# A change to a kernel

A Trainium2 kernel in raw Bass. Each change is traced through the code before it is run; then its result is given, and at the end why.

## The inputs

From the reference program:

~~~python
kernel_name = 'mk_gnn_preln_d4_gnn_r8_c2b613'
~~~

The reference program's inputs, by name, type and shape:

~~~text
x: float32 [1250, 512]
src: int32 [20000]
dst: int32 [20000]
edge_type_2: int32 [20000]
edge_weight: float32 [20000]
node_vec: float32 [1250]
L0_gnn_basis1: float32 [30, 512, 512]
L0_gnn_att1: float32 [2, 30]
L0_gnn_gate_w1: float32 [2, 512, 1]
L0_gnn_root1: float32 [512, 512]
L0_gnn_bias1: float32 [512]
L0_gnn_basis2: float32 [30, 512, 512]
L0_gnn_att2: float32 [2, 30]
L0_gnn_gate_w2: float32 [2, 512, 1]
L0_gnn_root2: float32 [512, 512]
L0_gnn_bias2: float32 [512]
L1_gnn_W0_1: float32 [512, 512]
L1_gnn_W1_1: float32 [512, 512]
L1_gnn_b1: float32 [512]
L1_gnn_W0_2: float32 [512, 512]
L1_gnn_W1_2: float32 [512, 512]
L1_gnn_b2: float32 [512]
L2_gnn_Ws_self: float32 [3, 512, 512]
L2_gnn_Ws_neigh: float32 [3, 512, 512]
L2_gnn_bs: float32 [3, 512]
L3_gnn_W: float32 [4, 512, 128]
L3_gnn_a: float32 [4, 256]
~~~

## The kernel

This version passes the check below. Parts that the changes do not touch are left out, as marked.

~~~python
from contextlib import ExitStack
import numpy as np
import concourse.bass as bass
from concourse import mybir
F32 = mybir.dt.float32
BF16 = mybir.dt.bfloat16
I32 = mybir.dt.int32
ALU = mybir.AluOpType
ACT = mybir.ActivationFunctionType
AX = mybir.AxisListType
NODES, H, EDGES, HEADS, LAT = 1250, 512, 20000, 4, 128
P = 125
NT = NODES // P
KT = H // 128
EC = EDGES // P
BUCKETS = NT * NT
CAP = 256
SLOTS = BUCKETS * CAP
CHUNKS = SLOTS // 128
BASES = 30
LN_EPS = 1e-5
NEG = -3.0e38
SLOPE = 0.2
RGCN0, RGCN1, CONV0, CONV1, SAGE0, SAGE1, SAGE2, GAT = range(8)
LAYERS = [RGCN0, RGCN1, CONV0, CONV1, SAGE0, SAGE1, SAGE2]
def is_rgcn(l):
    return l in (RGCN0, RGCN1)
def is_conv(l):
    return l in (CONV0, CONV1)
def is_sage(l):
    return l in (SAGE0, SAGE1, SAGE2)
def act_groups(l):
    return 3 if is_rgcn(l) else 1
def vec_groups(l):
    return 0 if l == GAT else 1
def build(nc, a, out):
    ctx = ExitStack()
    with ctx:
        def sb(name, shape, dt=F32):
            return ctx.enter_context(nc.sbuf_tensor(name, shape, dt))
        def sem(name):
            return ctx.enter_context(nc.semaphore(name))
        def scratch(name, shape, dt):
            return nc.dram_tensor(name, shape, dt, kind="Internal").ap()
# ... lines 45 to 55 left out
        adj = big[:, 0:12500].bitcast(BF16).rearrange("p (r k n) -> p r k n", r=2, k=NT)
        selfs = big[:, 12500:].rearrange("p (t f) -> p t f", t=NT)
        zr = sb("zr", [128, 15360])
# ... lines 59 to 71 left out
        bias = sb("bias", [128, 2, H])
        work = sb("work", [128, 8, H])
# ... lines 74 to 113 left out
        ps = ctx.enter_context(nc.psum_tensor("ps", [128, 8, 512], F32))
# ... lines 115 to 137 left out
        total_in = sem("total_in")
# ... lines 139 to 179 left out
        deg_mm = sem("deg_mm")
        deg_out = sem("deg_out")
        gat_in = sem("gat_in")
        a_in = sem("a_in")
        score_w_ready = sem("score_w_ready")
        score_mm = sem("score_mm")
        score_row = sem("score_row")
        top_ready = sem("top_ready")
        top_transposed = sem("top_transposed")
        top_row = sem("top_row")
        rows_stored = sem("rows_stored")
        adrow_in = sem("adrow_in")
        headrow_in = [sem(f"headrow_in{n}") for n in range(2)]
        typed_in = sem("typed_in")
        x3_in = sem("x3_in")
        pos_ready = sem("pos_ready")
        neg_ready = sem("neg_ready")
        below = sem("below")
        expd = sem("expd")
        attn = sem("attn")
        attn_used = sem("attn_used")
        head_out = sem("head_out")
        stored = sem("stored")
        gat_typed = sem("gat_typed")
        work_flat = work[:, :, :].rearrange("p a b -> p (a b)")
        h_flat = h_all[:, :, :].rearrange("p a b -> p (a b)")
        wts_flat = wts[:, :, :, :].rearrange("p r k f -> p (r k f)")
        def pair_hot(m):
            def view(flat, floats):
                return flat[:, floats].bitcast(BF16).rearrange("p (v c j) -> p v c j", c=128, j=4)
            if m % 3 < 2:
                hots = view(work_flat, slice(1536 * (m % 3), 1536 * (m % 3 + 1)))
                return [hots[:, v] for v in range(6)], hots[:, 0:2], hots[:, 2:6]
            nodes = view(h_flat, slice(8 * H, 9 * H))
            coefs = view(work_flat, slice(3072, 4096))
            return [nodes[:, v] for v in range(2)] + [coefs[:, v] for v in range(4)], nodes, coefs
        def slab(n):
            return big[0:P, 5 * NODES + NODES * (n % 4):5 * NODES + NODES * (n % 4 + 1)]
        bucket = rk[0:P, 1600:1760]
        first_diag = rk[0:P, 1760:1760 + P]
        same_tile = rk[0:P, 1888:1888 + P]
        later_tile = zr[0:P, 6400:6400 + P]
        drops = zr[0:P, 6528:6528 + EC]
        tails = zr[0:P, 6688:6688 + NT]
        starts = zr[0:P, 6698:6698 + NT]
        faults = zr[0:P, 6708:6708 + 4]
        skipped = zr[:, 6712:6713]
        rank = rk[0:P, 2016:2176]
        high = rk[0:P, 2176:2336]
        first_stats = rk[0:P, 2336:2336 + 6 * NT].rearrange("p (t v) -> p t v", v=6)
        first_mv = rk[0:P, 2396:2396 + 4 * NT].rearrange("p (t v) -> p t v", v=4)
        hh = zr[:, 0:NT * HEADS * (LAT + 1)].rearrange("p (t h f) -> p t h f", t=NT, h=HEADS)
        z0 = NT * HEADS * (LAT + 1)
        ad_rows = zr[:, z0:z0 + 4 * NODES].rearrange("p (h c) -> p h c", h=HEADS)
        neg_t = zr[:, z0 + 4 * NODES:z0 + 6 * NODES].rearrange("p (n c) -> p n c", n=2)
        attn_t = zr[:, z0 + 6 * NODES:z0 + 8 * NODES].rearrange("p (n c) -> p n c", n=2)
        hT_gat = zr[:, 10360:10360 + H * NT * P // 128].rearrange("p (t k c) -> p t k c", t=NT, k=KT)
        type1_in = zr[0:P, 7680:7680 + 5 * NODES].bitcast(BF16).rearrange("p (k n) -> p k n", k=NT)
        pos_t = h_flat[:, 0:3 * NODES].rearrange("p (n c) -> p n c", n=3)
        total_row = h_flat[0:P, 3 * NODES:4 * NODES]
        head_rows = wts_flat[:, 0:4 * NODES].rearrange("p (n v c) -> p n v c", n=2, v=2)
        top_rows = wts_flat[0:2 * NT, 4 * NODES:4 * NODES + 2 * P].rearrange("p (n c) -> p n c", n=2)
        score_rows = wts[0:8, 1].rearrange("p k f -> p (k f)")[:, 0:NODES]
        neg_vec = work_flat[0:P, 8 * H - NODES:8 * H]
        max_t = edges[0:P, 0:NODES].rearrange("p (k c) -> p k c", k=NT)
        a_both = work[:, 0:2, :]
        rden = work[:, 4, 64:64 + NT]
        minus_slope_dst = work[:, 4, 128:128 + 4 * NT].rearrange("p (t v) -> p t v", v=4)
        minus_dst = work[:, 4, 192:192 + 4 * NT].rearrange("p (t v) -> p t v", v=4)
        score = work[:, 4, 256:256 + 8 * NT].rearrange("p (t v) -> p t v", v=8)
        top = work[:, 4, 336:336 + 4 * NT].rearrange("p (h t) -> p h t", h=HEADS)
        score2 = work[:, 5, 0:8 * NT].rearrange("p (h v t) -> p h v t", h=HEADS, v=2)
        def hT_tile(g):
            return hT[:, g % 2] if g < NT * GAT else hT_gat[:, g - NT * GAT]
        TOP_ROWS_AT = 3
        def vector_neg(i):
            return i >= (HEADS - 2) * NT and i % 2 == 1
        def top_bank(h):
            return 3 if h in (1, 2) else 7
        block = ctx.enter_context(nc.Block())
        def overflowed(eng):
            eng.wait_ge(overflow_ready, 1)
            return eng.value_load(overflow[0:1, 0:1], min_val=0, max_val=1)
        def rest_tiles_before(l):
            return NT * sum(not is_conv(m) for m in range(l))
        def rest_before(l):
            n = NT * sum(2 if is_rgcn(m) else 1 if is_sage(m) else 0 for m in range(l))
            return n + (NT if l > SAGE0 else 0)
        def rows(ap2d, t):
            return ap2d[t * P:(t + 1) * P, :]
        def z_before(l, kind):
            return NT * sum(kind(m) for m in range(l))
        def agg_before(l):
            return NT * l
        def splits_before(l):
            return NT * sum(2 if is_rgcn(m) else 1 if is_sage(m) else 0 for m in range(l))
        def loads_before(l):
            return sum(4 if is_rgcn(m) or m == GAT else 3 for m in range(l))
        def wait_tiles(eng, n):
            if n <= NT * GAT:
                eng.wait_ge(zvec_mm, n)
            else:
                eng.wait_ge(zact_mm, z_before(GAT, act_groups) + n - NT * GAT)
        FIRST_BASIS2 = 12
        BEFORE_Z = 46
        NBAS = 2 * BASES
        EARLY = NBAS
        FIRST_STD = 18
        @block.sync
        def _(sp):
# ... lines 290 to 293 left out
            def load_basis2(n):
                b, kh = divmod(n, 2)
                buffers = 4 if n < EARLY else 2
                if n >= buffers:
                    sp.wait_ge(basis2_used, n - buffers + 1)
                sp.dma_start(early_ring[:, n % 4] if n < EARLY else basis2_ring[:, n % 2],
                             a["L0_gnn_basis2"][b].rearrange("(k p) f -> p k f", p=128)[:, 2 * kh:2 * kh + 2, :]
                             ).then_inc(basis2_in[n % 4], 16)
# ... lines 302 to 337 left out
            def load_rests(l, src):
                wait_tiles(sp, NT * (l + 1))
                rels = 2 if is_rgcn(l) else 1
                for n in range(NT * rels if l != SAGE0 else 2 * NT):
                    t, r = divmod(n % NT if l == SAGE0 else n, rels)
                    if rest_before(l) + n:
                        sp.wait_ge(rest_used, rest_before(l) + n)
                    sp.dma_start(rest_slab, src(r, t)).then_inc(rest_in, 16)
            def typed_rest(r, t):
                return typed_rest_d[:, r, :, t * P:(t + 1) * P]
            def count_rest(r, t):
                return count_rest_d[:, t, :].rearrange("p (k c) -> p k c", k=NT)
            sp.wait_ge(pair_typed, NT * NT // 2)
            sp.dma_start(typed_d, adj[0:P]).then_inc(typed_stored, 16)
            with sp.If(general != 0):
                load_rests(RGCN0, typed_rest)
            for n in range(EARLY, NBAS):
                load_basis2(n)
            with sp.If(general != 0):
                load_rests(RGCN1, typed_rest)
            for l in (CONV0, CONV1):
                for t in range(NT):
                    n = (l - CONV0) * NT + t
                    if n == 0:
                        sp.wait_ge(agg_mm, agg_before(CONV0))
                        sp.wait_ge(typed_stored, 16)
                        sp.dma_start(adj[0:P, 0], count_d).then_inc(count_in, 16)
                    if n >= 4:
                        sp.wait_ge(agg_mm, agg_before(CONV0) + n - 3)
                    sp.dma_start(slab(n), weight_d[t]).then_inc(slab_in[n % 4], 16)
            sp.dma_start(type1_in, typed_d[:, 1]).then_inc(typed_in, 16)
            sp.wait_ge(agg_mm, agg_before(SAGE0))
            sp.dma_start(adj[0:P, 1], typed_d[:, 0]).then_inc(typed_in, 16)
            with sp.If(general != 0):
                for l in (SAGE0, SAGE1, SAGE2):
                    load_rests(l, count_rest)
            sp.wait_ge(score_row, 1)
            sp.dma_start(rows_d[0], score_rows).then_inc(rows_stored, 16)
            sp.wait_ge(rows_stored, 16)
            for h in range(HEADS):
                sp.dma_start(ad_rows[:, h, :], rows_d[0, h].partition_broadcast(128)).then_inc(adrow_in, 16)
            def load_head_rows(h):
                sp.wait_ge(top_row, h + 1)
                sp.dma_start(rows_d[1].rearrange("(v h) (t c) -> h v t c", v=2, t=NT)[h], top_rows[:, h % 2, :]).then_inc(rows_stored, 16)
                sp.wait_ge(rows_stored, 16 * (h + 2))
                if h >= 2:
                    sp.wait_ge(expd, NT * (h - 1))
                for v in range(2):
                    sp.dma_start(head_rows[:, h % 2, v, :], rows_d[1, 4 * v + h].partition_broadcast(128)).then_inc(headrow_in[h % 2], 16)
            load_head_rows(0)
            load_head_rows(1)
            with sp.If(general != 0):
                for i in range(HEADS * NT):
                    if i >= 1:
                        sp.wait_ge(attn, i)
                    sp.dma_start(total_row, total_d[:, i % NT, :]).then_inc(total_in, 16)
                    if i % NT == TOP_ROWS_AT + 3 and 1 <= i // NT < HEADS - 1:
                        load_head_rows(i // NT + 1)
            with sp.Else():
                load_head_rows(2)
                load_head_rows(3)
            sp.wait_ge(head_out, HEADS)
            sp.dma_start(out.rearrange("(t p) f -> p t f", p=P), selfs[0:P]).then_inc(stored, 16)
            sp.wait_ge(stored, 16)
        @block.gpsimd
        def _(pool):
            pool.dma_start(att[:, 0, :], a["L0_gnn_att1"].rearrange("r b -> (r b)").partition_broadcast(128)).then_inc(att_in, 16)
            pool.dma_start(att[:, 1, :], a["L0_gnn_att2"].rearrange("r b -> (r b)").partition_broadcast(128)).then_inc(att_in, 16)
            pool.memset(ident[:, :], 0.0).then_inc(pool_step, 1)
            pool.memset(tri[:, :], 1.0).then_inc(pool_step, 1)
# ... lines 408 to 419 left out
            def load_layer(l):
                if is_rgcn(l):
                    s = str(l + 1)
                    pool.dma_start(wts[:, 2], a["L0_gnn_root" + s].rearrange("(k p) f -> p k f", p=128)).then_inc(weights_in, 16)
                    pool.dma_start(bias[:, l % 2], a["L0_gnn_bias" + s].partition_broadcast(128)).then_inc(weights_in, 16)
                    for r in range(2):
                        with nc.allow_non_contiguous_dma(reason="512 gate weights"):
                            pool.dma_start(gate_w[:, l % 2, :, r], a["L0_gnn_gate_w" + s][r].rearrange("(k p) o -> p (k o)", p=128)).then_inc(weights_in, 16)
                elif is_conv(l):
                    s = str(l - CONV0 + 1)
                    pool.dma_start(wts[:, 0], a["L1_gnn_W1_" + s].rearrange("(k p) f -> p k f", p=128)).then_inc(weights_in, 16)
                    pool.dma_start(wts[:, 2], a["L1_gnn_W0_" + s].rearrange("(k p) f -> p k f", p=128)).then_inc(weights_in, 16)
                    pool.dma_start(bias[:, l % 2], a["L1_gnn_b" + s].partition_broadcast(128)).then_inc(weights_in, 16)
                elif is_sage(l):
                    pool.dma_start(wts[:, 0], a["L2_gnn_Ws_neigh"][l - SAGE0].rearrange("(k p) f -> p k f", p=128)).then_inc(weights_in, 16)
                    pool.dma_start(wts[:, 2], a["L2_gnn_Ws_self"][l - SAGE0].rearrange("(k p) f -> p k f", p=128)).then_inc(weights_in, 16)
                    pool.dma_start(bias[:, l % 2], a["L2_gnn_bs"][l - SAGE0].partition_broadcast(128)).then_inc(weights_in, 16)
                else:
                    for hd in range(HEADS):
                        pool.dma_start(wts[:, 0, :, hd * LAT:(hd + 1) * LAT],
                                       a["L3_gnn_W"][hd].rearrange("(k p) f -> p k f", p=128)).then_inc(weights_in, 16)
            def load_x(q, src):
                if q >= 2:
                    pool.wait_ge(x_ready, q - 1)
                    pool.wait_ge(x_stored[q % 2], 16 * ((q - 2) // 2 + 1))
                pool.dma_start(xin[0:P, q % 2], src).then_inc(x_in[q % 2], 16)
# ... lines 446 to 450 left out
            for c in range(EC):
                pool.indirect_dma_start(table_d, bass.IndirectOffsetOnAxis(slot[:, c:c + 1], 0), rec[:, c, :], None,
                                        bounds_check=SLOTS - 1, oob_is_err=False).then_inc(scattered, 16)
            for l in LAYERS:
                wait_tiles(pool, NT * (l + 1))
                load_layer(l + 1)
                if l == SAGE2:
                    pool.wait_ge(split_done, splits_before(GAT))
                    for v in range(2):
                        pool.dma_start(a_both[:, v].rearrange("p (h f) -> p h f", h=HEADS),
                                       a["L3_gnn_a"][:, (1 - v) * LAT:(2 - v) * LAT].partition_broadcast(128)).then_inc(a_in, 16)
                if l in (RGCN1, CONV1, SAGE2):
# ... lines 463 to 466 left out
                    def load(t):
                        load_x(NT * blk + t, rows(a["x"] if blk == 0 else x_d[blk - 1], t))
                        if l == CONV1:
                            pool.dma_start(hin[0:P, t % 2], rows(hin_d, t)).then_inc(hin_in[t % 2], 16)
# ... lines 471 to 473 left out
                        q = NT * blk + t
                        pool.wait_ge(x_ready, q + 1)
                        pool.dma_start(rows(x_d[blk], t), xin[0:P, q % 2]).then_inc(x_stored[q % 2], 16)
                        if l == RGCN1:
                            pool.wait_ge(h_ready, NT * (l + 1) + t + 1)
                            pool.dma_start(rows(hin_d, t), h_all[0:P, t]).then_inc(hin_stored, 16)
                        if t + 2 < NT:
                            load(t + 2)
                    if l == RGCN1:
                        pool.wait_ge(hin_stored, 16 * NT)
            pool.wait_ge(x_stored[0], 16 * 15)
            pool.wait_ge(x_stored[1], 16 * 15)
            pool.dma_start(selfs[0:P], x_d[2].rearrange("(t p) f -> p t f", p=P)).then_inc(x3_in, 16)
            pool.wait_ge(agg_mm, agg_before(GAT))
            pool.memset(hh[:, :, :, LAT:LAT + 1], 1.0).then_inc(gat_in, 1)
        @block.tensor
        def _(pe):
            pe.wait_ge(const_ready, 6)
            def spread_firsts():
                pe.wait_ge(firsts_ready, 1)
                pe.matmul(ps[0:P, 4, 0:P], lhsT=ones_f[0:P, 0:P], rhs=first_diag, start=True, stop=True).then_inc(firsts_spread, 1)
            def carry_ranks():
                pe.wait_ge(tails_ready, 1)
                pe.matmul(ps[0:P, 5, 0:NT], lhsT=same_tile, rhs=tails, start=True, stop=True).then_inc(carry_ready, 1)
            def sum_faults():
                pe.wait_ge(faults_ready, 1)
                pe.matmul(ps[:, 4, 256:260], lhsT=ones_f[0:P, :], rhs=faults, start=True, stop=True).then_inc(faults_summed, 1)
            for n in range(NBAS):
                kh, b = divmod(n, BASES)
                if n == BASES:
                    pe.wait_ge(combined_out, 1)
# ... lines 505 to 517 left out
            def transpose_tile(l, t):
                g = NT * l + t
                pe.wait_ge(h_ready, g + 1)
                if g >= 2:
                    pe.wait_ge(hT_ready, g - 1)
                for k in range(KT):
                    last = pe.transpose(ps[:, g % 2, k * P:(k + 1) * P], h_all[0:P, t, k * 128:(k + 1) * 128], ident[0:P, 0:P])
                last.then_inc(transposed, 1)
            def product(bank, l, t, w):
                g = NT * l + t
                for k in range(KT):
                    last = pe.matmul(bank, lhsT=hT_tile(g)[:, k, :], rhs=w(k), start=(k == 0), stop=(k == KT - 1))
                return last
            def act_bank(q):
                if q >= 2:
                    pe.wait_ge(zact_out, q - 1)
                return ps[0:P, 2 + q % 2, :]
            def vec_bank(q):
                if q >= 2:
                    pe.wait_ge(zvec_out, q - 1)
                return ps[0:P, 4 + q % 2, :]
# ... lines 539 to 552 left out
            def weight_products(l):
# ... lines 554 to 565 left out
                for t in range(NT):
# ... lines 567 to 571 left out
                    if is_rgcn(l):
                        product(act_bank(qa)[:, 0:2], l, t, lambda k: gate_w[:, l % 2, k, :]).then_inc(zact_mm, 1)
                        for r in range(2):
                            product(act_bank(qa + 1 + r), l, t, lambda k: wts[:, r, k, :]).then_inc(zact_mm, 1)
                    else:
                        last = product(act_bank(qa), l, t, lambda k: wts[:, 0, k, :])
# ... lines 578 to 647 left out
            with pe.Else():
                with pe.Fori(0, NT) as qd:
                    with pe.Fori(0, NT // 2) as qp:
                        pe.wait_ge(pair_typed, 5 * qd + qp + 1)
                        for bb in range(2):
                            def chunk(c, first, last_one):
                                pe.wait_ge(chunk_hot, (10 * qd + 2 * qp + bb) * EC + c + 2)
                                for v, (left, right) in enumerate((((1, 0), (0,)), ((0, 5), (0,)), ((0, 0), (1,)), ((0, 0), (2, 3, 4)))):
                                    for rr in right:
                                        last = pe.matmul(ps[:, bb, v * P:(v + 1) * P], lhsT=onehots[0:P, left[0], left[1], :],
                                                         rhs=onehots[0:P, 0, rr, 0:P], start=first and v == 0,
                                                         stop=last_one, skip_group_check=True)
                                last.then_inc(chunk_used, 1)
                            chunk(0, True, False)
                            with pe.Fori(1, EC - 1) as c:
                                chunk(c, False, False)
                            chunk(EC - 1, False, True)
                pe.wait_ge(pair_typed, BUCKETS // 2 + 1)
            aggregate(RGCN0)
            for l in LAYERS[1:]:
                weight_products(l)
                if l == SAGE0:
                    pe.wait_ge(count_in, 16)
                    pe.wait_ge(agg_out, agg_before(SAGE0))
                    for t in range(NT):
                        for k in range(NT):
                            last = pe.matmul(ps[0:P, 6, t:t + 1], lhsT=adj[0:P, 0, t, k * P:(k + 1) * P], rhs=ones_bf[0:P, 0:1],
                                             start=(k == 0), stop=(k == NT - 1))
                    last.then_inc(deg_mm, 1)
                    with pe.If(general != 0):
                        for t in range(NT):
                            pe.wait_ge(rest_in, 16 * (rest_before(l) + t + 1))
# ... lines 680 to 684 left out
            weight_products(GAT)
            def transpose_tops(h):
                pe.wait_ge(top_ready, h + 1)
                pe.transpose(ps[0:2 * NT, top_bank(h), 256:256 + P], score2[0:P, h].rearrange("p v t -> p (v t)"),
                             ident[0:P, 0:P]).then_inc(top_transposed, 1)
            pe.wait_ge(zact_out, z_before(GAT + 1, act_groups))
            transpose_tops(0)
            transpose_tops(1)
            pe.wait_ge(gat_in, 1)
            for h in range(HEADS):
                pe.wait_ge(top_row, max(2, h + 1))
                for k in range(NT):
                    if k == TOP_ROWS_AT and 1 <= h < HEADS - 1:
                        pe.wait_ge(head_out, h)
                        transpose_tops(h + 1)
                    pe.wait_ge(attn, h * NT + k + 1)
                    if k == 0 and h >= 2:
                        pe.wait_ge(head_out, h - 1)
                    for t in range(NT):
                        last = pe.matmul(ps[0:P, 4 * (h % 2) + t // 3, (t % 3) * (LAT + 1):(t % 3 + 1) * (LAT + 1)],
                                         lhsT=attn_t[0:P, (h * NT + k) % 2, t * P:(t + 1) * P], rhs=hh[0:P, k, h, :],
                                         start=(k == 0 and t % 3 == 0), stop=(k == NT - 1), skip_group_check=True)
                    last.then_inc(attn_used, 1)
        @block.scalar
        def _(act):
            act.wait_ge(const_ready, 6)
            act.wait_ge(att_in, 32)
            def copy_half(kh):
                act.wait_ge(basis_used, BASES * (kh + 1))
                for r in range(2):
                    last = act.activation(wts[:, r, 2 * kh:2 * kh + 2, :], ps[:, 2 * r:2 * r + 2, :], ACT.Copy)
                last.then_inc(combined_out, 1)
            def std(q):
                act.wait_ge(var_ready, q + 1)
                act.activation(mv[0:P, 2:3], mv[0:P, 1:2], ACT.Sqrt, bias=eps[0:P, :]).then_inc(std_ready, 1)
            for n in range(NBAS):
                b = n % BASES
# ... lines 722 to 725 left out
                if n == FIRST_STD:
                    act.wait_ge(first_var, 1)
                    act.activation(first_mv[:, :, 2], first_mv[:, :, 1], ACT.Sqrt, bias=eps[0:P, :]).then_inc(first_std, 1)
                for r in range(2):
                    last = act.activation(diag[:, 2 * (n % 2) + r, :], ident[:, :], ACT.Copy,
                                          scale=att[:, 0, r * BASES + b:r * BASES + b + 1])
                last.then_inc(diag_ready, 1)
            copy_half(1)
            def copy_hT(l, t):
                g = NT * l + t
                act.wait_ge(transposed, g + 1)
                if g >= 2 and l != GAT:
                    wait_tiles(act, g - 1)
                act.activation(hT_tile(g).rearrange("p k c -> p (k c)"), ps[:, g % 2, 0:KT * P], ACT.Copy).then_inc(hT_ready, 1)
            def empty_groups(l):
# ... lines 741 to 743 left out
                for t in range(NT):
# ... lines 745 to 752 left out
                    for r in range(2 if is_rgcn(l) else 1):
# ... lines 754 to 757 left out
                        elif l == GAT:
                            act.activation(hh[0:P, t, :, 0:LAT], bank.rearrange("p (h f) -> p h f", h=HEADS), ACT.Copy).then_inc(zact_out, 1)
                        else:
                            scale = gates[0:P, t % 2, r:r + 1] if is_rgcn(l) else 1.0
                            if s >= 2:
                                act.wait_ge(split_done, s - 1)
                            act.activation(zt[0:P, s % 2], bank, ACT.Copy, scale=scale)
                            act.activation(parts[0:P, r, 0, t, :], bank, ACT.Copy, scale=scale).then_inc(zact_out, 1)
                            s += 1
                        q += 1
# ... lines 768 to 771 left out
            def empty_pair(m):
                qd, qp = divmod(m, NT // 2)
                act.wait_ge(hot_used, m + 1)
                bank = 2 * m % 8
                def blk(v):
                    return ps[0:P, bank:bank + 2, v * P:(v + 1) * P]
                def typed(r):
                    return adj[0:P, r, qd, 2 * qp * P:2 * (qp + 1) * P].rearrange("p (n c) -> p n c", n=2)
                act.activation(typed(0), blk(0), ACT.Copy)
                act.activation(typed(1), blk(1), ACT.Copy, scale=-1.0).then_inc(pair_typed, 1)
                if qp == 0 and qd >= 2:
                    act.wait_ge(stage_out[qd % 2], 32 * (qd // 2))
                act.activation(stage_c[0:P, qd % 2, 2 * qp:2 * qp + 2, :], blk(2), ACT.Copy)
                act.activation(stage_w[0:P, qd % 2, 2 * qp:2 * qp + 2, :], blk(3), ACT.Copy).then_inc(pair_act, 1)
            general = overflowed(act)
            with act.If(general == 0):
                act.wait_ge(sum_moved, 1)
                for m in range(BUCKETS // 2):
# ... lines 790 to 792 left out
                if l in (RGCN1, CONV1, SAGE2):
                    blk0 = NT * (RGCN1, CONV1, SAGE2).index(l)
                    for t in range(NT):
                        std(blk0 + t)
            for t in range(NT):
                copy_hT(GAT, t)
            act.wait_ge(score_mm, NT)
            act.activation(score_rows[:, 0:8 * P].rearrange("p (n c) -> p n c", n=2), ps[0:8, 5:7, 0:4 * P], ACT.Copy)
            act.activation(score_rows[:, 8 * P:NODES], ps[0:8, 7, 0:2 * P], ACT.Copy).then_inc(score_row, 1)
            empty_groups(GAT)
            def copy_top_rows(h):
                act.wait_ge(top_transposed, h + 1)
                if h >= 2:
                    act.wait_ge(rows_stored, 16 * h)
                act.activation(top_rows[:, h % 2, :], ps[0:2 * NT, top_bank(h), 256:256 + P], ACT.Copy).then_inc(top_row, 1)
            def below_pos(i):
                h, k = divmod(i, NT)
                if k == 0:
                    act.wait_ge(headrow_in[h % 2], 32 * (h // 2 + 1))
                if i >= 3:
                    act.wait_ge(attn, i - 2)
                if not vector_neg(i):
                    act.activation(neg_t[0:P, i % 2], head_rows[0:P, h % 2, 1, :], ACT.Relu, bias=minus_slope_dst[0:P, k, h:h + 1])
                act.activation(pos_t[0:P, i % 3], head_rows[0:P, h % 2, 0, :], ACT.Relu, bias=minus_dst[0:P, k, h:h + 1]).then_inc(pos_ready, 1)
            copy_top_rows(0)
            copy_top_rows(1)
            below_pos(0)
            below_pos(1)
            for i in range(HEADS * NT):
                act.wait_ge(below, i + 1)
                act.activation(pos_t[0:P, i % 3], pos_t[0:P, i % 3], ACT.Exp, scale=-1.0).then_inc(expd, 1)
                if i + 2 < HEADS * NT:
                    below_pos(i + 2)
                if i % NT == TOP_ROWS_AT and 1 <= i // NT < HEADS - 1:
                    copy_top_rows(i // NT + 1)
        @block.vector
        def _(dve):
            steps = [0]
            def step(ins):
                steps[0] += 1
                ins.then_inc(dve_step, 1)
                dve.wait_ge(dve_step, steps[0])
            dve.wait_ge(const_ready, 6)
            dve.wait_ge(edge_in, 64)
            sd, quo, low = rk[0:P, 640:960], rk[0:P, 960:1280], rk[0:P, 1280:1600]
            dve.tensor_copy(sd, rk[0:P, 0:320].bitcast(I32))
            step(dve.tensor_scalar(rec[:, :, 2], rk[0:P, 320:480].bitcast(I32), 0, None, ALU.not_equal))
            step(dve.tensor_scalar(quo, sd, float(P), None, ALU.is_ge))
            for k in range(2, NT):
                step(dve.scalar_tensor_tensor(quo, sd, float(k * P), quo, ALU.is_ge, ALU.add))
# ... lines 843 to 846 left out
            qs, qd = quo[:, 0:EC], quo[:, EC:2 * EC]
            dve.tensor_scalar(first_diag, ident[0:P, 0:P], qd[:, 0:1], None, ALU.mult).then_inc(firsts_ready, 1)
            dve.scalar_tensor_tensor(bucket, qd, float(NT), qs, ALU.mult, ALU.add)
            dve.memset(same_dst[:, :, 0:1], 0.0)
# ... lines 851 to 860 left out
            step(dve.scalar_tensor_tensor(later_tile, ps[0:P, 4, 0:P], qd[:, EC - 1:EC], tri[0:P, 0:P], ALU.is_lt, ALU.mult))
            dve.tensor_reduce(faults[:, 0:1], later_tile, AX.X, ALU.max)
            step(dve.tensor_tensor(drops[:, 0:EC - 1], qd[:, 1:EC], qd[:, 0:EC - 1], ALU.is_lt))
            dve.tensor_reduce(faults[:, 1:2], drops[:, 0:EC - 1], AX.X, ALU.max)
# ... lines 865 to 871 left out
            step(dve.tensor_scalar(drops, rank, CAP + 0.5, None, ALU.is_ge))
            dve.tensor_reduce(faults[:, 2:3], drops, AX.X, ALU.max).then_inc(faults_ready, 1)
            step(dve.tensor_scalar(high, rank, 128.5, -float(128 * CHUNKS - 1), ALU.is_ge, ALU.mult))
            step(dve.scalar_tensor_tensor(high, bucket, 2.0, high, ALU.mult, ALU.add))
# ... lines 876 to 878 left out
            step(dve.tensor_reduce(skipped, ps[:, 4, 256:260], AX.X, ALU.add))
            dve.tensor_scalar(overflow[:, :], skipped, 0.5, None, ALU.is_ge).then_inc(overflow_ready, 1)
            step(dve.tensor_scalar(skipped, skipped, float(SLOTS), None, ALU.mult))
            dve.tensor_scalar(slot, rank, skipped[0:P], None, ALU.add).then_inc(slots_ready, 1)
            def norm_relu(q, xt, ht):
                step(dve.bn_stats(stats[0:P, :], xt))
                dve.bn_aggr(mv[0:P, 0:2], stats[0:P, :]).then_inc(var_ready, 1)
                dve.wait_ge(std_ready, q + 1)
                step(dve.reciprocal(mv[0:P, 3:4], mv[0:P, 2:3]))
                step(dve.tensor_scalar(ht, xt, mv[0:P, 0:1], mv[0:P, 3:4], ALU.subtract, ALU.mult))
                dve.tensor_scalar(ht, ht, 0.0, None, ALU.max).then_inc(h_ready, 1)
            def sum_basis2(n, sums):
                b, kh = divmod(n, 2)
# ... lines 892 to 918 left out
            for t in range(NT):
                dve.tensor_scalar(h_all[0:P, t], h_all[0:P, t], 0.0, None, ALU.max).then_inc(h_ready, 1)
            summed = [BEFORE_Z]
            for n in range(6, BEFORE_Z):
                sum_basis2(n, early_sum)
            def one_more(l):
                if l == RGCN0 and summed[0] < EARLY:
                    sum_basis2(summed[0], early_sum)
                    summed[0] += 1
            dve.wait_ge(node_in, 16)
            def self_terms_and_splits(l):
                s = splits_before(l)
                dve.wait_ge(weights_in, 16 * loads_before(l + 1))
                for t in range(NT):
# ... lines 933 to 946 left out
                    else:
                        dve.tensor_tensor(selfs[0:P, t], bank, bias[0:P, l % 2, :], ALU.add).then_inc(zvec_out, 1)
                    one_more(l)
            def epilogue(l, t):
# ... lines 951 to 960 left out
                if l in (RGCN0, CONV0, SAGE0, SAGE1):
                    dve.tensor_scalar(h_all[0:P, t], tmp, 0.0, None, ALU.max).then_inc(h_ready, 1)
                    return
                q = NT * (RGCN1, CONV1, SAGE2).index(l) + t
# ... lines 965 to 991 left out
                def first(ins):
                    started[0] += 1
                    ins.then_inc(raw_step, 1)
                    dve.wait_ge(raw_step, started[0])
# ... lines 996 to 1014 left out
                        def mark(ins):
                            done[0] += 1
                            ins.then_inc(raw_step, 1)
                        def wait_marks():
                            dve.wait_ge(raw_step, started[0] + (5 * qd + qp) * per_pair + done[0])
# ... lines 1020 to 1034 left out
                        def blk(v):
                            return ps[0:P, 0:2, v * P:(v + 1) * P]
                        def cols(ap):
                            return ap[:, bass.ds(qp * (2 * P), 2 * P)].rearrange("p (n c) -> p n c", n=2)
# ... lines 1039 to 1091 left out
            def score_weights(n):
                v, kp = divmod(n, 2)
                if n == 0:
                    dve.wait_ge(weights_in, 16 * loads_before(GAT + 1))
                    dve.wait_ge(a_in, 32)
                prod = hin[:, :, :]
                step(dve.tensor_tensor(prod, wts[:, 0, 2 * kp:2 * kp + 2, :], a_both[:, v:v + 1, :].broadcast_to([128, 2, H]), ALU.mult))
                step(dve.tensor_reduce(score_w[:, 2 * kp:2 * kp + 2, 4 * v:4 * v + 4], prod.rearrange("p k (h f) -> p k h f", h=HEADS), AX.X, ALU.add))
                dve.engine_nop().then_inc(score_w_ready, 1)
            for l in LAYERS[1:]:
# ... lines 1102 to 1104 left out
                if l == SAGE0:
                    dve.wait_ge(deg_mm, 1)
                    step(dve.tensor_copy(inv_deg[0:P, :], ps[0:P, 6, 0:NT]))
                    with dve.If(general != 0):
                        dve.wait_ge(rest_used, rest_before(l) + NT)
                        dve.tensor_tensor(inv_deg[0:P, :], inv_deg[0:P, :], ps[0:P, 7, 0:NT], ALU.add).then_inc(rest_degree, 1)
                        dve.wait_ge(rest_degree, 1)
                    step(dve.tensor_scalar(inv_deg[0:P, :], inv_deg[0:P, :], 1.0, None, ALU.max))
                    dve.reciprocal(inv_deg[0:P, :], inv_deg[0:P, :]).then_inc(deg_out, 1)
                    dve.wait_ge(deg_out, 1)
                add_rests(l)
                for t in range(NT):
                    epilogue(l, t)
                    if l == SAGE2 and 1 <= t <= 4:
                        score_weights(t - 1)
                if l == SAGE1:
                    dve.wait_ge(typed_in, 32)
                    dve.tensor_tensor(adj[0:P, 1], adj[0:P, 1], type1_in, ALU.add).then_inc(gat_typed, 1)
            step(dve.tensor_scalar(adj[0:P, 0], adj[0:P, 0], 0.0, NEG, ALU.is_equal, ALU.mult))
            dve.wait_ge(score_mm, NT)
            step(dve.tensor_copy(score[0:P].rearrange("p t v -> p (t v)"), ps[0:P, 4, 0:8 * NT]))
            dve.tensor_scalar(minus_dst[0:P], score[0:P, :, 0:4], -1.0, None, ALU.mult)
            dve.tensor_scalar(minus_slope_dst[0:P], score[0:P, :, 0:4], -SLOPE, None, ALU.mult)
            def tile_top(h, t):
                step(dve.tensor_tensor_reduce(max_t, adj[0:P, 0, :, t * P:(t + 1) * P], ad_rows[0:P, h, :].rearrange("p (k c) -> p k c", k=NT),
                                              1.0, NEG, ALU.add, ALU.max, top[0:P, h, t:t + 1]))
            def finish_tops(h):
                src = score[0:P, :, 4 + h]
                step(dve.tensor_tensor(top[0:P, h], top[0:P, h], src, ALU.add))
                step(dve.scalar_tensor_tensor(top[0:P, h], top[0:P, h], SLOPE, top[0:P, h], ALU.mult, ALU.max))
                dve.tensor_tensor(score2[0:P, h, 0], top[0:P, h], src, ALU.subtract)
                dve.scalar_tensor_tensor(score2[0:P, h, 1], src, -SLOPE, top[0:P, h], ALU.mult, ALU.add).then_inc(top_ready, 1)
            dve.wait_ge(adrow_in, 16 * HEADS)
            for h in range(2):
                for t in range(NT):
                    tile_top(h, t)
                finish_tops(h)
            def finish_head(h):
                dve.wait_ge(attn_used, NT * (h + 1))
                b0 = 4 * (h % 2)
                den = ps[0:P, b0:b0 + 3, 0:3 * (LAT + 1)].rearrange("p n (c f) -> p n c f", c=3)[:, :, :, LAT]
                step(dve.tensor_scalar(rden[0:P, 0:9].rearrange("p (n c) -> p n c", n=3), den, 1e-30, None, ALU.max))
                step(dve.tensor_scalar(rden[0:P, 9:10], ps[0:P, b0 + 3, LAT:LAT + 1], 1e-30, None, ALU.max))
                step(dve.reciprocal(rden[0:P], rden[0:P]))
                for t in range(NT):
                    c0 = (t % 3) * (LAT + 1)
                    x = selfs[0:P, t, h * LAT:(h + 1) * LAT]
                    last = dve.scalar_tensor_tensor(x, ps[0:P, b0 + t // 3, c0:c0 + LAT], rden[0:P, t:t + 1], x, ALU.mult, ALU.add)
                last.then_inc(head_out, 1)
            dve.wait_ge(gat_typed, 1)
            dve.wait_ge(x3_in, 16)
            def smaller(i):
                h, k = divmod(i, NT)
                if vector_neg(i):
                    dve.tensor_scalar(neg_vec, head_rows[0:P, h % 2, 1, :], minus_slope_dst[0:P, k, h:h + 1], 0.0,
                                      ALU.add, ALU.max).then_inc(neg_ready, 1)
                    dve.wait_ge(neg_ready, sum(vector_neg(j) for j in range(i + 1)))
                dve.wait_ge(pos_ready, i + 1)
                neg = neg_vec if vector_neg(i) else neg_t[0:P, i % 2]
                dve.tensor_tensor(pos_t[0:P, i % 3], pos_t[0:P, i % 3], neg, ALU.min).then_inc(below, 1)
            def attention(count, ready):
                smaller(0)
                for i in range(HEADS * NT):
                    if i + 1 < HEADS * NT:
                        smaller(i + 1)
                    dve.wait_ge(expd, i + 1)
                    if i >= 2:
                        dve.wait_ge(attn_used, i - 1)
                    ready(i)
                    dve.tensor_tensor(attn_t[0:P, i % 2], pos_t[0:P, i % 3], count(i), ALU.mult).then_inc(attn, 1)
                    if i % NT == 1 and i > NT:
                        finish_head(i // NT - 1)
                    if i // NT + 2 < HEADS:
                        tile_top(i // NT + 2, i % NT)
                        if i % NT == NT - 1:
                            finish_tops(i // NT + 2)
                finish_head(HEADS - 1)
            steps_before = steps[0]
            with dve.If(general == 0):
                attention(lambda i: adj[0:P, 1, i % NT, :], lambda i: None)
            with dve.Else():
                steps[0] = steps_before
                attention(lambda i: total_row, lambda i: dve.wait_ge(total_in, 16 * (i + 1)))
_INS = ["x", "src", "dst", "edge_type_2", "edge_weight", "node_vec",
        "L0_gnn_basis1", "L0_gnn_att1", "L0_gnn_gate_w1", "L0_gnn_root1", "L0_gnn_bias1",
# ... lines 1190 to 1192 left out
def kernel(**inputs):
# ... lines 1194 to 1197 left out
    for name in _INS:
        arr = np.ascontiguousarray(inputs[name])
        arrays[f"in_{name}"] = arr
        args[name] = nc.dram_tensor(f"in_{name}", arr.shape, mybir.dt.from_np(arr.dtype), kind="ExternalInput").ap()
    out = nc.dram_tensor("out_x", (NODES, H), F32, kind="ExternalOutput").ap()
# ... lines 1203 to 1206 left out
~~~

## The check

Each version is built for the chip and then run in the instruction-level simulator with its race detector on. The run must end, and the outputs must be finite and agree with the reference within bounds. A version can fail by a data race, a semaphore race, a deadlock, NaN or inf, wrong values, a read of memory that it has not written, or a refusal by the build. The simulator fills memory that was never written with NaN and refuses most reads of bytes that still belong to an earlier tile.

## Change 1, to the kernel above

~~~diff
--- before.py
+++ after.py
@@ -192,11 +192,11 @@
         headrow_in = [sem(f"headrow_in{n}") for n in range(2)]
         typed_in = sem("typed_in")
         x3_in = sem("x3_in")
-        pos_ready = sem("pos_ready")
-        neg_ready = sem("neg_ready")
         below = sem("below")
+        clamped = sem("clamped")
         expd = sem("expd")
         attn = sem("attn")
+        attn_pool = sem("attn_pool")
         attn_used = sem("attn_used")
         head_out = sem("head_out")
         stored = sem("stored")
@@ -231,29 +231,31 @@
         hh = zr[:, 0:NT * HEADS * (LAT + 1)].rearrange("p (t h f) -> p t h f", t=NT, h=HEADS)
         z0 = NT * HEADS * (LAT + 1)
         ad_rows = zr[:, z0:z0 + 4 * NODES].rearrange("p (h c) -> p h c", h=HEADS)
-        neg_t = zr[:, z0 + 4 * NODES:z0 + 6 * NODES].rearrange("p (n c) -> p n c", n=2)
-        attn_t = zr[:, z0 + 6 * NODES:z0 + 8 * NODES].rearrange("p (n c) -> p n c", n=2)
+        attn_t = zr[:, z0 + 4 * NODES:z0 + 8 * NODES].rearrange("p (n c) -> p n c", n=4)
         hT_gat = zr[:, 10360:10360 + H * NT * P // 128].rearrange("p (t k c) -> p t k c", t=NT, k=KT)
         type1_in = zr[0:P, 7680:7680 + 5 * NODES].bitcast(BF16).rearrange("p (k n) -> p k n", k=NT)
-        pos_t = h_flat[:, 0:3 * NODES].rearrange("p (n c) -> p n c", n=3)
+        logit_t = h_flat[:, 0:3 * NODES].rearrange("p (n c) -> p n c", n=3)
         total_row = h_flat[0:P, 3 * NODES:4 * NODES]
         head_rows = wts_flat[:, 0:4 * NODES].rearrange("p (n v c) -> p n v c", n=2, v=2)
         top_rows = wts_flat[0:2 * NT, 4 * NODES:4 * NODES + 2 * P].rearrange("p (n c) -> p n c", n=2)
         score_rows = wts[0:8, 1].rearrange("p k f -> p (k f)")[:, 0:NODES]
-        neg_vec = work_flat[0:P, 8 * H - NODES:8 * H]
         max_t = edges[0:P, 0:NODES].rearrange("p (k c) -> p k c", k=NT)
         a_both = work[:, 0:2, :]
         rden = work[:, 4, 64:64 + NT]
-        minus_slope_dst = work[:, 4, 128:128 + 4 * NT].rearrange("p (t v) -> p t v", v=4)
-        minus_dst = work[:, 4, 192:192 + 4 * NT].rearrange("p (t v) -> p t v", v=4)
+        slope_dst = work[:, 4, 128:128 + 4 * NT].rearrange("p (t v) -> p t v", v=4)
+        minus_slope_dst = work[:, 5, 128:128 + 4 * NT].rearrange("p (t v) -> p t v", v=4)
+        minus_rest_dst = work[:, 4, 192:192 + 4 * NT].rearrange("p (t v) -> p t v", v=4)
         score = work[:, 4, 256:256 + 8 * NT].rearrange("p (t v) -> p t v", v=8)
         top = work[:, 4, 336:336 + 4 * NT].rearrange("p (h t) -> p h t", h=HEADS)
         score2 = work[:, 5, 0:8 * NT].rearrange("p (h v t) -> p h v t", h=HEADS, v=2)
         def hT_tile(g):
             return hT[:, g % 2] if g < NT * GAT else hT_gat[:, g - NT * GAT]
         TOP_ROWS_AT = 3
-        def vector_neg(i):
-            return i >= (HEADS - 2) * NT and i % 2 == 1
+        def on_pool(i):
+            return i % 3 == 2
+        def wait_attn(eng, n):
+            i = n - 1
+            eng.wait_ge(attn_pool if on_pool(i) else attn, sum(on_pool(j) == on_pool(i) for j in range(n)))
         def top_bank(h):
             return 3 if h in (1, 2) else 7
         block = ctx.enter_context(nc.Block())
@@ -389,7 +391,7 @@
             with sp.If(general != 0):
                 for i in range(HEADS * NT):
                     if i >= 1:
-                        sp.wait_ge(attn, i)
+                        wait_attn(sp, i)
                     sp.dma_start(total_row, total_d[:, i % NT, :]).then_inc(total_in, 16)
                     if i % NT == TOP_ROWS_AT + 3 and 1 <= i // NT < HEADS - 1:
                         load_head_rows(i // NT + 1)
@@ -486,6 +488,20 @@
             pool.dma_start(selfs[0:P], x_d[2].rearrange("(t p) f -> p t f", p=P)).then_inc(x3_in, 16)
             pool.wait_ge(agg_mm, agg_before(GAT))
             pool.memset(hh[:, :, :, LAT:LAT + 1], 1.0).then_inc(gat_in, 1)
+            def attention(count, ready):
+                for i in range(HEADS * NT):
+                    if on_pool(i):
+                        pool.wait_ge(expd, i + 1)
+                        if i >= 4:
+                            pool.wait_ge(attn_used, i - 3)
+                        ready(i)
+                        pool.tensor_tensor(attn_t[0:P, i % 4], logit_t[0:P, i % 3], count(i), ALU.mult).then_inc(attn_pool, 1)
+            pool.wait_ge(gat_typed, 1)
+            general = overflowed(pool)
+            with pool.If(general == 0):
+                attention(lambda i: adj[0:P, 1, i % NT, :], lambda i: None)
+            with pool.Else():
+                attention(lambda i: total_row, lambda i: pool.wait_ge(total_in, 16 * (i + 1)))
         @block.tensor
         def _(pe):
             pe.wait_ge(const_ready, 6)
@@ -697,12 +713,12 @@
                     if k == TOP_ROWS_AT and 1 <= h < HEADS - 1:
                         pe.wait_ge(head_out, h)
                         transpose_tops(h + 1)
-                    pe.wait_ge(attn, h * NT + k + 1)
+                    wait_attn(pe, h * NT + k + 1)
                     if k == 0 and h >= 2:
                         pe.wait_ge(head_out, h - 1)
                     for t in range(NT):
                         last = pe.matmul(ps[0:P, 4 * (h % 2) + t // 3, (t % 3) * (LAT + 1):(t % 3 + 1) * (LAT + 1)],
-                                         lhsT=attn_t[0:P, (h * NT + k) % 2, t * P:(t + 1) * P], rhs=hh[0:P, k, h, :],
+                                         lhsT=attn_t[0:P, (h * NT + k) % 4, t * P:(t + 1) * P], rhs=hh[0:P, k, h, :],
                                          start=(k == 0 and t % 3 == 0), stop=(k == NT - 1), skip_group_check=True)
                     last.then_inc(attn_used, 1)
         @block.scalar
@@ -805,24 +821,17 @@
                 if h >= 2:
                     act.wait_ge(rows_stored, 16 * h)
                 act.activation(top_rows[:, h % 2, :], ps[0:2 * NT, top_bank(h), 256:256 + P], ACT.Copy).then_inc(top_row, 1)
-            def below_pos(i):
-                h, k = divmod(i, NT)
-                if k == 0:
-                    act.wait_ge(headrow_in[h % 2], 32 * (h // 2 + 1))
-                if i >= 3:
-                    act.wait_ge(attn, i - 2)
-                if not vector_neg(i):
-                    act.activation(neg_t[0:P, i % 2], head_rows[0:P, h % 2, 1, :], ACT.Relu, bias=minus_slope_dst[0:P, k, h:h + 1])
-                act.activation(pos_t[0:P, i % 3], head_rows[0:P, h % 2, 0, :], ACT.Relu, bias=minus_dst[0:P, k, h:h + 1]).then_inc(pos_ready, 1)
             copy_top_rows(0)
             copy_top_rows(1)
-            below_pos(0)
-            below_pos(1)
             for i in range(HEADS * NT):
+                h, k = divmod(i, NT)
                 act.wait_ge(below, i + 1)
-                act.activation(pos_t[0:P, i % 3], pos_t[0:P, i % 3], ACT.Exp, scale=-1.0).then_inc(expd, 1)
-                if i + 2 < HEADS * NT:
-                    below_pos(i + 2)
+                if on_pool(i):
+                    act.activation(logit_t[0:P, i % 3], logit_t[0:P, i % 3], ACT.Relu, bias=minus_slope_dst[0:P, k, h:h + 1]).then_inc(clamped, 1)
+                    act.wait_ge(clamped, sum(on_pool(j) for j in range(i + 1)))
+                    act.activation(logit_t[0:P, i % 3], logit_t[0:P, i % 3], ACT.Exp, scale=-1.0).then_inc(expd, 1)
+                else:
+                    act.activation(logit_t[0:P, i % 3], logit_t[0:P, i % 3], ACT.Exp, scale=-1.0, bias=slope_dst[0:P, k, h:h + 1]).then_inc(expd, 1)
                 if i % NT == TOP_ROWS_AT and 1 <= i // NT < HEADS - 1:
                     copy_top_rows(i // NT + 1)
         @block.vector
@@ -1123,7 +1132,8 @@
             step(dve.tensor_scalar(adj[0:P, 0], adj[0:P, 0], 0.0, NEG, ALU.is_equal, ALU.mult))
             dve.wait_ge(score_mm, NT)
             step(dve.tensor_copy(score[0:P].rearrange("p t v -> p (t v)"), ps[0:P, 4, 0:8 * NT]))
-            dve.tensor_scalar(minus_dst[0:P], score[0:P, :, 0:4], -1.0, None, ALU.mult)
+            dve.tensor_scalar(minus_rest_dst[0:P], score[0:P, :, 0:4], SLOPE - 1.0, None, ALU.mult)
+            dve.tensor_scalar(slope_dst[0:P], score[0:P, :, 0:4], SLOPE, None, ALU.mult)
             dve.tensor_scalar(minus_slope_dst[0:P], score[0:P, :, 0:4], -SLOPE, None, ALU.mult)
             def tile_top(h, t):
                 step(dve.tensor_tensor_reduce(max_t, adj[0:P, 0, :, t * P:(t + 1) * P], ad_rows[0:P, h, :].rearrange("p (k c) -> p k c", k=NT),
@@ -1155,23 +1165,23 @@
             dve.wait_ge(x3_in, 16)
             def smaller(i):
                 h, k = divmod(i, NT)
-                if vector_neg(i):
-                    dve.tensor_scalar(neg_vec, head_rows[0:P, h % 2, 1, :], minus_slope_dst[0:P, k, h:h + 1], 0.0,
-                                      ALU.add, ALU.max).then_inc(neg_ready, 1)
-                    dve.wait_ge(neg_ready, sum(vector_neg(j) for j in range(i + 1)))
-                dve.wait_ge(pos_ready, i + 1)
-                neg = neg_vec if vector_neg(i) else neg_t[0:P, i % 2]
-                dve.tensor_tensor(pos_t[0:P, i % 3], pos_t[0:P, i % 3], neg, ALU.min).then_inc(below, 1)
+                if k == 0:
+                    dve.wait_ge(headrow_in[h % 2], 32 * (h // 2 + 1))
+                if i >= 3:
+                    wait_attn(dve, i - 2)
+                dve.scalar_tensor_tensor(logit_t[0:P, i % 3], head_rows[0:P, h % 2, 0, :], minus_rest_dst[0:P, k, h:h + 1],
+                                         head_rows[0:P, h % 2, 1, :], ALU.add, ALU.min).then_inc(below, 1)
             def attention(count, ready):
                 smaller(0)
                 for i in range(HEADS * NT):
                     if i + 1 < HEADS * NT:
                         smaller(i + 1)
-                    dve.wait_ge(expd, i + 1)
-                    if i >= 2:
-                        dve.wait_ge(attn_used, i - 1)
-                    ready(i)
-                    dve.tensor_tensor(attn_t[0:P, i % 2], pos_t[0:P, i % 3], count(i), ALU.mult).then_inc(attn, 1)
+                    if not on_pool(i):
+                        dve.wait_ge(expd, i + 1)
+                        if i >= 4:
+                            dve.wait_ge(attn_used, i - 3)
+                        ready(i)
+                        dve.scalar_tensor_tensor(attn_t[0:P, i % 4], logit_t[0:P, i % 3], 1.0, count(i), ALU.min, ALU.mult).then_inc(attn, 1)
                     if i % NT == 1 and i > NT:
                         finish_head(i // NT - 1)
                     if i // NT + 2 < HEADS:
~~~

### Trace

1. The hunks in order.
- Semaphores: `pos_ready` and `neg_ready` go; `clamped` and `attn_pool` come.
- Views: `neg_t` and a two-slot `attn_t` become a four-slot `attn_t` over the same `zr` floats; `pos_t` becomes `logit_t`; `neg_vec` goes; `minus_slope_dst` moves to `work[:,5,128:168]`; `slope_dst` and `minus_rest_dst` take the old places in `work[:,4]`.
- `on_pool(i)` is `i % 3 == 2`; `wait_attn(eng, n)` picks the semaphore of item n-1.
- SP: the `total_row` loop uses `wait_attn`.
- GpSimd: a new loop multiplies every third item.
- TensorE: `wait_attn`, slot index mod 4.
- ScalarE: `below_pos` goes; Exp takes a bias, or Relu then Exp on pool items.
- VectorE: new scalars, a fused `smaller`, multiply with `ALU.min` 1.0.

2. Algebra. Before, the exponent was -min(relu(r0 - d), relu(r1 - 0.2d)), where r0 and r1 are the two head rows. Now `smaller` gives L = min(r0 + (0.2-1)d, r1), so L - 0.2d = min(r0 - d, r1 - 0.2d). The plain path takes exp(-L + 0.2d) with `slope_dst`, then min with 1.0, which equals the relu before the exponential. The pool path applies Relu with bias -0.2d, then exp(-x). Both give the old value up to rounding.

3. Can exp overflow before the min? For a neighbour L - 0.2d is about zero or more, since `top` is a maximum. For a non-neighbour it can be negative, and overflow needs a gap near 88. For a source with no edge, `top` is about 0.2 × -3e38 = -6e37, and exp gives inf; then min(inf, 1.0) is 1 and times count 0 is 0. So no NaN follows, but an inf would sit in `logit_t`. With 20000 edges over 1250 nodes the mean is 16; if the edges are uniform, which the printed lines do not show, an empty row is improbable. This stays as a small residual risk.

4. Slots of `logit_t`. `smaller(i)` for i >= 3 calls `wait_attn(dve, i - 2)`, whose item is i-3. Trips: `smaller(3)` waits `attn` >= 1 (item 0); `smaller(5)` waits `attn_pool` >= 1 (item 2); `smaller(39)` waits for item 36 on `attn`, items 0..36 not on pool being 25. The slot i%3 was last read by item i-3, so the wait is exact. In between ScalarE rewrites the slot in place only after `below` >= i+1. On pool items Relu and Exp are back to back on the same bytes; `clamped` is waited at 1 for i=2 and 13 for i=38, so the read follows the write's completion. ScalarE's removed `attn` wait is covered, because its write follows DVE's `below`.

5. Slots of `attn_t`. Item i writes slot i%4; for i >= 4 both engines wait `attn_used` >= i-3, so TensorE has consumed items 0..i-4. Item 4 waits 1, item 5 (pool) waits 2, item 38 (pool) waits 35. TensorE reads slot `(h * NT + k) % 4` after `wait_attn(pe, h*NT+k+1)`, the exact producer: item 2 needs `attn_pool` 1, item 3 needs `attn` 3. One completion per engine semaphore, in queue order for DVE; successive pool items are also separated by their own `expd` and `attn_used` waits. The Trainium skill (GPSIMD Engine Reference) warns that consecutive Pool instructions are no barrier between cores, but the attention products read only the same partitions, and none of their inputs was written by Pool. Could two of them signal out of order? An instruction's increment comes when all eight cores are done, and each core takes them in order, so the count stands for the earlier one.

6. Do the new `attn_t` floats still hold live data? z0 = 10·4·129 = 5160, so `attn_t` is floats 10160..15160. `hT_gat` is 10360..15360 and `type1_in` is 7680..13930. The last read of `hT_gat` is in `weight_products(GAT)`. A first write needs `expd`, from `below`, from `headrow_in`, from `top_row`, from `top_transposed`, which TensorE issues after those products and completes in order (the skill's tensor-engine page). That chain covers GpSimd too. `type1_in` is read by the add that signals `gat_typed`; GpSimd waits it, DVE does too. `ad_rows` ends at 10160, so it does not overlap. `logit_t` on `h_flat` is covered by the same chain, since the transposes precede.

7. New scalars. `score2` is `work[:,5,0:80]`; 128:168 is clear of it. The other row-4 items are at 64, 192, 256, 336. Whether left-out code uses row 5 in the GAT phase is not printed. DVE writes the three tables before the `tile_top` calls, each a `step` waited on `dve_step`, so later DVE reads of `minus_rest_dst` follow completion. ScalarE reads `slope_dst` and `minus_slope_dst` only after `below`, signalled by a later DVE instruction.

8. `head_rows`. The reader is now DVE, with `headrow_in[h % 2]` waited at 32·(h//2+1) when k is 0. Reloading head h waits `expd` >= NT·(h-1): 10 for h=2, 20 for h=3. An `expd` of 10 implies `below` 10, hence DVE has finished reading head 0. That closes the overwrite.

9. Circular waits? DVE issues `smaller(20)` at i=19, needing load 2: `top_row` 3 comes after ScalarE item 13, `top_transposed` 3 from TensorE at item 13, which needs `head_out` 1 from `finish_head(0)` at i=11. That needs `attn_used` 10, so pool item 8, which needs `expd` 9 and `attn_used` 5: met. For `smaller(30)` at i=29: `top_row` 4 after ScalarE item 23, needing `head_out` 2 at i=21 and `top_ready` 4 at i=19: met. `smaller(i+1)` waits item i-2; if that is pool's, it needs `expd` i-1 and `attn_used` i-5, both from earlier work.

10. The general branch. SP loads `total_row` i only after item i-1 by its own semaphore; both consumers wait `total_in` 16(i+1). Item i-1 itself waited for load i-1, so the chain is total. GpSimd reads `overflow` through `overflowed`, with its own wait.

11. Legality. GpSimd's new multiply touches only SBUF (`logit_t`, `adj` or `total_row`, `attn_t`), all at partition 0. DVE's two new `scalar_tensor_tensor` calls each take two SBUF inputs both starting at partition 0, one with a [P,1] scalar and add/min ops, the other with the scalar 1.0 and min/mult ops, so the quadrant warning is not met. `adj[0:P,1]` is complete before GpSimd reads it, by `pool.wait_ge(gat_typed, 1)`.

12. Weighing. No printed line leaves an access unordered or a wait without its increment. The riskiest new access is GpSimd's write to `attn_t` slots shared with DVE, closed by `pool.wait_ge(attn_used, i - 3)` together with `wait_attn(pe, h * NT + k + 1)`. The leftover doubts are an inf from the unclamped exponential and unseen uses of work row 5. The forecast is a pass.

Verdict before the run: it passes the check (chance of passing: 82 in 100).

### Result

The version produced NaN or inf.

~~~text
NonfiniteError: dt.float32@h_all_set:[[5120, 125], [1, 1250]]_acted has 11794 nonfinite elements, 7.548159999999999%
~~~

## Trying a fix

Step 3 named this overflow but let it stand. `h_all` is the tensor under `logit_t`; 11794 of one [125, 1250] slot's 156250 values, 7.548%, are nonfinite at ScalarE's output. The refusal precedes the later `ALU.min`, so the clamp must precede the biased Exp.

~~~diff
--- before.py
+++ after.py
@@ -1170,6 +1170,11 @@
                 if i >= 3:
                     wait_attn(dve, i - 2)
-                dve.scalar_tensor_tensor(logit_t[0:P, i % 3], head_rows[0:P, h % 2, 0, :], minus_rest_dst[0:P, k, h:h + 1],
-                                         head_rows[0:P, h % 2, 1, :], ALU.add, ALU.min).then_inc(below, 1)
+                logit = dve.scalar_tensor_tensor(logit_t[0:P, i % 3], head_rows[0:P, h % 2, 0, :], minus_rest_dst[0:P, k, h:h + 1],
+                                                 head_rows[0:P, h % 2, 1, :], ALU.add, ALU.min)
+                if on_pool(i):
+                    logit.then_inc(below, 1)
+                else:
+                    step(logit)
+                    dve.tensor_scalar(logit_t[0:P, i % 3], logit_t[0:P, i % 3], slope_dst[0:P, k, h:h + 1], None, ALU.max).then_inc(below, 1)
             def attention(count, ready):
                 smaller(0)
~~~

For VectorE's items L is now at least 0.2d before `below`, so the exponent -L + 0.2d is at most zero and Exp stays finite; GpSimd's items already have Relu. `step` orders the in-place pair, and `steps_before` restores its count for the Else branch. `below` still rises once per item. The remaining risk is a second fault, perhaps an ordering between GpSimd and another engine, that the early stop hid. Chance of passing: 82 in 100.

The patched version passed the check.

The run confirms that with L held at 0.2d or more before the biased Exp no nonfinite value remains and nothing else fails; the patched version was not run on a chip. The patch removes the inf where it arose; by the code's arithmetic the product with the count stays the same up to rounding. It adds a VectorE pass and a `step` wait for each item off Pool, and leaves the late `ALU.min` with 1.0 redundant. Running ScalarE's Relu on every item would be another place to mend.

## Why change 1 failed

The rule is the check's: outputs must be finite, and the simulator already refused an activation's output, so a bound applied by a later instruction comes too late. Before the change `ACT.Relu` in `below_pos`, with VectorE's `ALU.max` against 0.0 for the `vector_neg` items, kept the exponent at or below 0 for every entry, masked ones included.

On a chip, not run, `min` gives 1 and the zero count gives 0, so by the code's arithmetic only the checker objects.

The trace in hindsight. Step 3 went wrong. It wrote "an inf would sit in `logit_t`", then closed with "This stays as a small residual risk". It weighed only empty rows, by a mean of 16 edges, and set the gap near 88 aside without asking what bounds a non-neighbour's score. No printed line bounds it, since `top` is a maximum over neighbours. An empty column would give 125 infs, and 11794 = 94·125 + 44, so empty columns alone do not explain the count. The step also treated the later min as enough.

The printed code pointed there: the removed lines held `ACT.Relu` before Exp, and the Pool path, whose product has no min, keeps it.

Step 12 named the inf as a doubt but ranked a slot write above it. The recounted numbers of steps 4, 5, 6, 8 and 9 hold.

To carry over. When a change moves a clamp from before an exponential to after it, bound the exponent over the masked entries too: a check that fails inf on the way sees the activation's output before the later min.
